# A change to a kernel

A Trainium2 kernel in raw Bass. Each change is traced through the code before it is run; then its result is given, and at the end why.

## The inputs

From the reference program:

~~~python
kernel_name = 'mk_adaln_d1_jaxref_r8_3d26af'
~~~

The reference program's inputs, by name, type and shape:

~~~text
L0_attn_x: float32 [32, 256, 128]
L0_attn_wq: float32 [128, 8, 128]
L0_attn_wk: float32 [128, 8, 128]
L0_attn_wv: float32 [128, 8, 128]
L0_attn_wo: float32 [8, 128, 128]
L0_ffn_Wr: float32 [128, 8]
L0_ffn_br: float32 [8]
L0_ffn_W1: float32 [8, 128, 512]
L0_ffn_b1: float32 [8, 512]
L0_ffn_W2: float32 [8, 512, 128]
L0_ffn_b2: float32 [8, 128]
L0_c: float32 [32, 128]
L0_wmod: float32 [128, 768]
~~~

## The kernel

This version passes the check below. Parts that the changes do not touch are left out, as marked.

~~~python
import math
from contextlib import ExitStack
import numpy as np
import concourse.bass as bass
from concourse import mybir
F32 = mybir.dt.float32
F16 = mybir.dt.float16
BF16 = mybir.dt.bfloat16
I32 = mybir.dt.int32
U32 = mybir.dt.uint32
ALU = mybir.AluOpType
ACT = mybir.ActivationFunctionType
AX = mybir.AxisListType
def adaln_block(nc, x, wq, wk, wv, wo, wr, br, w1, b1, w2, b2, c, wmod, rope_cos, rope_sin, out):
    NB, T, M = x.shape
    H, D = wq.shape[1], wq.shape[2]
    P = 128
    TT = T // P
    HD = H * D
    NU = 2 * TT
# ... lines 21 to 27 stand in the diff
    FC = F // P
    NTOK = NB * T
    NTT = NB * TT
# ... lines 31 to 38 left out
    LATE = 4
# ... lines 40 to 51 left out
    with ctx:
        phase = [ctx]
        def sb(name, shape, dt=F32):
            return phase[0].enter_context(nc.sbuf_tensor(name, shape, dt))
# ... lines 56 to 59 left out
        x_all = sb("x_all", [P, NB * TT, M])
# ... lines 61 to 75 left out
        mv2 = [sb(f"mv2{k}", [P, TT, 2]) for k in range(2)]
# ... lines 77 to 137 left out
        h_t = sb("h_t", [P, T])
        h_hi = [sb(f"h_hi{k}", [P, T], F16) for k in range(2)]
        h_lo = [sb(f"h_lo{k}", [P, T], F16) for k in range(2)]
        xn = sb("xn", [P, TT, M])
        den = sb("den", [P, 2, TT])
        ssq = [sb(f"ssq{k}", [P, NU * H]) for k in range(2)]
        bst = sb("bst", [P, TT, 6])
        mv = [sb(f"mv{k}", [P, TT, 2]) for k in range(2)]
        vx = sb("vx", [P, NCH])
        rms_eps = sb("rms_eps", [P, NU * H])
        ln_eps = sb("ln_eps", [P, TT])
        minus_half = sb("minus_half", [P, NCH])
        three_halves = sb("three_halves", [P, NCH])
        half_vx = sb("half_vx", [P, NCH])
        ln_vx = sb("ln_vx", [P, NCH])
# ... lines 153 to 158 stand in the diff
        top_l = sb("top_l", [P, TT, 8])
        lg_m = sb("lg_m", [P, TT, E])
        e_lg = sb("e_lg", [P, TT, E])
# ... lines 162 to 168 left out
        e_gap = sb("e_gap", [P, TT])
        w_den = sb("w_den", [P, TT])
        one_hot = sb("one_hot", [P, TT * K, E])
# ... lines 172 to 178 stand in the diff
        SC = [ps(f"scores{k}", [P, 512]) for k in range(2)]
        OP = [ps(f"pv{k}", [P, 512]) for k in range(2)]
        names = """w_in c_in wv_in const_in x_in0 x_in1 ga_in0 ga_in1 consts_ready ones_ready silu_done ct_done
# ... lines 182 to 192 stand in the diff
            back_in1 back_in2 back_in3 back_in4 back_in5 first_done mix_done gated sum_done out_stored0 out_stored1
            out_stored2 out_stored3 late_var late_guess late_root late_xn late_turned late_h2 late_logits late_max
            late_less late_exp late_back late_rows late_score late_gap late_tanh late_best late_which late_chosen
            late_counts late_prefix late_place late_tagged late_weights late_scattered""".split()
        S = {n: sem(n) for n in names}
        def wait(e, name, value):
            if isinstance(value, int) and value <= 0:
                return
            e.wait_ge(S[name], value)
        counted = {}
        def alone(e, name, value):
            if isinstance(value, int):
                wait(e, name, value)
            else:
                if e not in counted:
                    counted[e] = e.alloc_register("awaited")
                e.reg_mov(counted[e], value)
                e.wait_ge(S["consts_ready"], 1)
                e.wait_ge(S[name], counted[e])
# ... lines 212 to 222 left out
        STEPS = ONE_HOT
        SUMS = 3
# ... lines 225 to 230 stand in the diff
            e = n * E // 2 + h // 2
            staged, hi, lo = (k_t, w1_hi, w1_lo) if h % 2 == 0 else (q_t, w2_hi, w2_lo)
# ... lines 233 to 248 left out
        def entries(e, column, name="entry"):
# ... lines 250 to 254 left out
            def fetch(i):
                if i == NEARLY:
                    e.wait_ge(S["table_step"], TABLE_STEPS)
# ... lines 258 to 267 left out
        def _(sp):
            sp.dma_start(c_sb, c).then_inc(S["c_in"], 16)
            sp.dma_start(wmod_sb, wmod).then_inc(S["c_in"], 16)
            sp.dma_start(x_all[:, 0:TT, :], x[0].rearrange("(t p) m -> p t m", p=P)).then_inc(S["x_in0"], 16)
            sp.dma_start(x_all[:, TT:2 * TT, :], x[1].rearrange("(t p) m -> p t m", p=P)).then_inc(S["x_in1"], 16)
# ... lines 273 to 279 left out
            sp.dma_start(wr_sb[:, :], wr).then_inc(S["router_in"], 16)
            for t in range(TT):
                sp.dma_start(br_sb[:, t * E:(t + 1) * E], br.rearrange("(o e) -> o e", o=1))\
                    .then_inc(S["router_in"], 16)
            sp.dma_start(b_rows[0:E * FC, :], b1.rearrange("e (k p) -> (e k) p", p=P)).then_inc(S["b_in"], 16)
            sp.dma_start(b_rows[E * FC:E * FC + E, :], b2).then_inc(S["b_in"], 16)
            for k in range(2):
                mine = slice(k * E // 2, (k + 1) * E // 2)
                sp.dma_start(k_t[k][:, :, :].rearrange("c h t -> c (h t)").rearrange("c (e f) -> c e f", f=F),
# ... lines 289 to 295 stand in the diff
                    .then_inc(S["filled"], 16)
            sp.wait_ge(S["guard_done"], 4)
# ... lines 298 to 303 left out
            with sp.Fori(1, NB // 2) as half:
                for parity in range(2):
                    sp.wait_ge(S[f"x_in{parity}"], 16 * half)
                    sp.dma_start(x_all[:, bass.ds(half * (2 * TT) + parity * TT, TT), :],
                                 xv[:, bass.ds(half * (2 * TT) + parity * TT, TT), :])\
                        .then_inc(S[f"x_in{parity}"], 16)
            with sp.Fori(1, NB // 2) as half:
                for parity in range(2):
                    row = bass.ds(half * 2 + parity, 1)
# ... lines 313 to 318 left out
            sp.wait_ge(S["table_step"], EARLY_STEPS)
# ... lines 320 to 327 left out
        def _(pool):
# ... lines 329 to 337 left out
            pool.memset(before_bf[:, :], 0.0).then_inc(S["iota_done"], 1)
            pool.memset(filler[:, :, :], 0.0).then_inc(S["iota_done"], 1)
            pool.iota(token_at[:, :, :].rearrange("p (n g) j -> p n g j", g=GT),
                      pattern=[[P * GT * K, GROUPS], [K, GT], [1, K]], base=0, channel_multiplier=GT * K,
                      allow_small_or_imprecise_dtypes=True).then_inc(S["iota_done"], 1)
            pool.iota(iota_e[:, :], pattern=[[1, E]], base=0, channel_multiplier=0,
                      allow_small_or_imprecise_dtypes=True).then_inc(S["iota_done"], 1)
            pool.wait_ge(S["iota_done"], 2)
            pool.affine_select(out=before_bf[:, :], in_=before_bf[:, :], compare_op=ALU.is_ge, fill=1.0,
                               base=0, pattern=[[-1, P]], channel_multiplier=1).then_inc(S["iota_done"], 1)
            pool.memset(filler[:, :, M:RW], SKIP).then_inc(S["iota_done"], 1)
            pool.iota(base_e[:, :], pattern=[[REGION, E]], base=0, channel_multiplier=0,
                      allow_small_or_imprecise_dtypes=True).then_inc(S["iota_done"], 1)
            pool.memset(ones_e[:, :], 1.0).then_inc(S["iota_done"], 1)
            for size, entries in ((BIG, slice(0, NBIG)), (TILE, slice(NBIG, NENT))):
                some = entries.stop - entries.start
                pool.iota(entry_no[:, entries], pattern=[[1, some]], base=0, channel_multiplier=0,
                          allow_small_or_imprecise_dtypes=True).then_inc(S["iota_done"], 1)
                pool.iota(entry_row[:, entries], pattern=[[size, some]], base=0, channel_multiplier=0,
                          allow_small_or_imprecise_dtypes=True).then_inc(S["iota_done"], 1)
            for zero in (big_to[:, 0:1], small_to[:, 0:1], big_n[:, E:E + 1], early_n[:, E:E + 1], rest_n[:, E:E + 1]):
                pool.memset(zero, 0.0).then_inc(S["iota_done"], 1)
            pool.memset(ones_bf[:, :], 1.0).then_inc(S["iota_done"], 1)
            pool.memset(ones_row[:, :], 1.0).then_inc(S["iota_done"], 1)
# ... lines 362 to 375 stand in the diff
                _, X, A, B, C, R, N2, RT, ST = live
                other = 1 - parity
                def roots():
                    ssq_in, r = ssq[other], rr[other]
                    wait(pool, "guess_done", 2 * (n + 1))
                    wait(pool, "sq_done", cap(NU * H * n, NU * H * NB))
# ... lines 382 to 394 stand in the diff
                def newton():
                    r = rr[other]
                    wait(pool, "guess_done", 2 * (n + 2))
                    pool.tensor_tensor(out=correction[:, :], in0=guess[:, :], in1=guess[:, :], op=ALU.mult)\
                        .then_inc(S["newton_step"], 1)
                    wait(pool, "newton_step", 4 * (n + 1) + 2)
                    pool.tensor_tensor(out=correction[:, :], in0=correction[:, :], in1=half_vx[:, :], op=ALU.mult)\
                        .then_inc(S["newton_step"], 1)
                    wait(pool, "newton_step", 4 * (n + 1) + 3)
                    pool.tensor_tensor(out=correction[:, :], in0=correction[:, :], in1=three_halves[:, :], op=ALU.add)\
                        .then_inc(S["newton_step"], 1)
                    wait(pool, "newton_step", 4 * (n + 2))
                    wait(pool, "exp_done", cap(2 * H * (n - 2), 2 * H * NB))
                    wait(pool, "xn_ready", cap(TT * n, TT * NB))
# ... lines 409 to 414 stand in the diff
                    pool.tensor_tensor(out=roped[parity][:, u, heads], in0=roped[parity][:, u, heads],
                                       in1=rope_b[:, u % 2, heads], op=ALU.add).then_inc(S["add_done"], 1)
                def scale_queries(t):
                    wait(pool, "rr_done", n + 2)
                    wait(pool, "add_done", H * n)
                    v = roped[other][:, t, :].rearrange("p (h d) -> p h d", h=H)
                    r = rr[other][:, t * H:(t + 1) * H].rearrange("p (h o) -> p h o", o=1).to_broadcast([P, H, D])
                    pool.tensor_tensor(out=v, in0=v, in1=r, op=ALU.mult).then_inc(S["qs_done"], 1)
                def gated_residual():
                    b = n - 3
                    a = acc[other]
                    wait(pool, "acc_done", H * TT * (b + 1))
                    pool.wait_ge(S[f"ga_in{other}"], 16 * (half + (parity - 3) // 2 + 1))
                    pool.tensor_tensor(out=a[:, :, :], in0=a[:, :, :],
                                       in1=ga_b[other][:, :].rearrange("p (o m) -> p o m", o=1)
                                           .to_broadcast([P, TT, M]), op=ALU.mult).then_inc(S["x2_done"], 1)
                    xs = x_all[:, bass.ds(TT * b, TT), :]
                    wait(pool, "x2_done", 2 * b + 1)
                    pool.tensor_tensor(out=xs, in0=xs, in1=a[:, :, :], op=ALU.add).then_inc(S["x2_done"], 1)
                def scatter(t):
                    b = n - 6
                    alone(pool, "place_ready", b + 1)
                    alone(pool, "rows_tagged", b + 1)
                    for j in range(K):
                        at = place[parity][:, t * K + j:t * K + j + 1]
                        pool.indirect_dma_start(
                            out=x_rows, out_offset=bass.IndirectOffsetOnAxis(ap=at, axis=0),
# ... lines 442 to 444 left out
                if X or A or B or C or R or N2:
                    roots()
                if R:
                    gated_residual()
                if A:
# ... lines 450 to 455 stand in the diff
                    b = n - 6
                    wait(pool, "place_e_done", b + 1)
                    pe3 = place_e[:, :, :].rearrange("p t (o e) -> p t o e", o=1).to_broadcast([P, TT, K, E])
                    pool.tensor_tensor(out=place_k[:, :, :].rearrange("p (t j) e -> p t j e", j=K),
# ... lines 460 to 467 left out
                if RT:
                    b = n - 5
                    wait(pool, "route_step", STEPS * b + E_REC)
# ... lines 471 to 476 stand in the diff
                if ST:
                    b = n - 6
                    wait(pool, "first_weight", b + 1)
                    w = weights[:, bass.ds(TT * b, TT), :]
# ... lines 481 to 484 left out
                    add(4)
                if now:
# ... lines 487 to 498 stand in the diff
                    wait(pool, "gap_exp", b)
                    pool.tensor_tensor(out=gap[:, :].rearrange("p (t o) -> p t o", o=1), in0=top_s[:, :, 1:2],
                                       in1=top_s[:, :, 0:1], op=ALU.subtract).then_inc(S["gapped"], 1)
                if A:
                    add(6)
                if RT:
# ... lines 505 to 511 left out
                    pool.tensor_tensor(out=counts[parity][:, :], in0=counts[other][:, :], in1=chosen[:, 0, :],
# ... lines 513 to 528 left out
        def _(act):
# ... lines 530 to 538 left out
            nc.scalar.activation(roped[1][:, 1, :], UN[1][:, :], ACT.Copy, scale=WS).then_inc(S["wvo_scaled"], 1)
# ... lines 540 to 544 left out
            def body(half, parity, live):
                n = 2 * half + parity
                _, X, A, B, C, R, N2, RT, ST = live
                for h in range(H):
                    if C:
                        b = n - 2
                        g = H * b + h
                        if h == 0:
                            wait(act, "rr_done", b + 3)
# ... lines 554 to 558 left out
                        nc.scalar.activation(probs[:, h % NPR, 0:T], SC[h % 2][:, 0:T], ACT.Exp,
                                             scale=r[:, kc:kc + 1]).then_inc(S["exp_done"], 1)
                        nc.scalar.activation(probs[:, h % NPR, T:T + P], SC[h % 2][:, T:T + P], ACT.Exp,
                                             scale=r[:, kc + H:kc + H + 1]).then_inc(S["exp_done"], 1)
                    if isinstance(n, int) and n in (0, 1):
                        staged, hi, _ = expert_weights(n, h)
                        wait(act, f"w_ex_in{n}", 32)
                        nc.scalar.activation(hi, staged, ACT.Copy, scale=WS).then_inc(S["ex_hi_done"], 1)
                    if X and h == H_AT:
                        b = n + 1
                        wait(act, "tx_done", b + 1)
                        wait(act, "h_ready", b)
                        nc.scalar.activation(h_t[:, :], UN[1][:, 0:T], ACT.Identity,
                                             scale=mod_t[:, 1, bass.ds(b, 1)],
                                             bias=mod_t[:, 0, bass.ds(b, 1)]).then_inc(S["ht32_done"], 1)
# ... lines 574 to 581 left out
                    if A:
# ... lines 583 to 585 left out
                        if h == 0:
                            wait(act, "chain_done", SUMS * n + 1)
# ... lines 588 to 592 left out
                    if X and h == H_AT:
                        b = n + 1
                        wait(act, "ht32_done", b + 1)
                        wait(act, "vw_done", TT * (b - 1))
                        nc.scalar.activation(h_hi[1 - parity][:, :], h_t[:, :], ACT.Copy)\
                            .then_inc(S["hhi_done"], 1)
                    if B and h in TURNED:
# ... lines 600 to 603 left out
                        wait(act, "tr_done", NU * b + list(TURNED).index(h) + 1)
# ... lines 605 to 610 left out
                    if h == 1 and (X or A or B or C or R or N2):
                        wait(act, "chain_done", SUMS * (n + 2))
                        nc.scalar.activation(ln_vx[:, :], vx[:, :], ACT.Ln).then_inc(S["guess_done"], 1)
                        wait(act, "guess_done", 2 * (n + 1) + 1)
                        wait(act, "rr_done", n + 1)
                        nc.scalar.activation(guess[:, :], ln_vx[:, :], ACT.Exp, scale=-0.5)\
                            .then_inc(S["guess_done"], 1)
                    if B and h in VALUES:
                        b, t = n - 1, VALUES[h]
                        wait(act, "vw_done", TT * b + t + 1)
                        wait(act, "o_done", H * (b - 1))
# ... lines 622 to 627 stand in the diff
                        wait(act, "scored", b)
                        nc.scalar.activation(e_lg[:], lg_m[:], ACT.Exp).then_inc(S["route_exp"], 1)
                    if ST and h == 0:
# ... lines 631 to 634 left out
                    if N2 and h == H2_AT:
                        b = n - 4
                        wait(act, "h2t_done", b + 1)
# ... lines 638 to 641 left out
                        nc.scalar.activation(h2_late[:, b - LAST, :] if late else h2_t[:, :], UN[1][:, 0:T],
                                             ACT.Identity,
                                             scale=mod_t[:, 3, bass.ds(b, 1)],
                                             bias=mod_t[:, 2, bass.ds(b, 1)]).then_inc(S["h2t_copied"], 1)
            iterations(act, body)
        @block.vector
        def _(dve):
# ... lines 649 to 661 left out
            nc.vector.tensor_scalar(guard_a, guard_a, 1.0, None, ALU.subtract).then_inc(S["guard_done"], 1)
# ... lines 663 to 666 left out
            for k in range(2):
                nc.vector.scalar_tensor_tensor(out=wqk_lo[:, k * HD:(k + 1) * HD], in0=roped[0][:, k, :], scalar=WS,
                                               in1=wqk_hi[:, k * HD:(k + 1) * HD], op0=ALU.mult, op1=ALU.subtract)\
# ... lines 670 to 676 stand in the diff
                (5, 0): (TOP_S0, TOP_S1), (5, 1): (TOP_I0,), (5, 2): (TOP_I1,), (5, 3): (TOP_F,),
                (6, 1): (ONE_HOT,)}
            steps = [0]
            def link(ins):
                steps[0] += 1
                ins.then_inc(S["table_step"], 1)
                dve.wait_ge(S["table_step"], steps[0])
# ... lines 684 to 700 left out
            def early_rows():
                link(nc.vector.tensor_reduce(out=tile_e[:, 0:NEARLY], in_=behind[:, 0:NEARLY, :], op=ALU.add, axis=AX.X))
                link(nc.vector.tensor_tensor(out=behind[:, 0:NEARLY, :], in0=behind[:, 0:NEARLY, :],
                                             in1=by_entry(big_step[:, :], NEARLY), op=ALU.mult))
                link(nc.vector.tensor_reduce(out=tile_r[:, 0:NEARLY], in_=behind[:, 0:NEARLY, :], op=ALU.add, axis=AX.X))
            def early_table():
                nc.vector.tensor_tensor(out=table[:, 1, 0:NEARLY], in0=tile_r[:, 0:NEARLY], in1=entry_row[:, 0:NEARLY],
                                        op=ALU.add).then_inc(S["table_step"], 1)
                nc.vector.tensor_scalar(table[:, 0, 0:NEARLY], tile_e[:, 0:NEARLY], float(E - 1), None, ALU.min)\
                    .then_inc(S["table_step"], 1)
                nc.vector.tensor_scalar(table[:, 2, 0:NEARLY], tile_e[:, 0:NEARLY], float(E - 1), float(F), ALU.min,
                                        ALU.mult).then_inc(S["table_step"], 1)
            def body(half, parity, live, heads=H):
# ... lines 714 to 741 stand in the diff
                        own = alone if step in (TOP_S0, TOP_S1, TOP_I0, TOP_I1) else wait
                        own(dve, "route_step", at + k)
                    lg = OP[0][:, BESIDE:BESIDE + TT * E].rearrange("p (t e) -> p t e", t=TT)
                    if step in (TOP_L0, TOP_L1):
                        t = step - TOP_L0
                        if t == 0:
                            alone(dve, "rt_done", b + 1)
                        ins = nc.vector.max(top_l[:, t, :], lg[:, t, :])
                    elif step == LESS_TOP:
                        after(TOP_L1)
                        wait(dve, "route_exp", b)
                        ins = nc.vector.tensor_tensor(out=lg_m[:, :, :], in0=lg,
                                                      in1=top_l[:, :, 0:1].to_broadcast([P, TT, E]), op=ALU.subtract)
                    elif step == E_SUM:
                        wait(dve, "route_exp", b + 1)
                        ins = nc.vector.tensor_reduce(out=e_sum[:, :], in_=e_lg[:, :, :], op=ALU.add, axis=AX.X)
# ... lines 758 to 772 left out
                    elif step == ONE_HOT:
                        after(TOP_F)
                        wait(dve, "place_k_done", b)
                        ins = nc.vector.tensor_tensor(
                            out=one_hot[:, :, :],
                            in0=iota_e[:, :].rearrange("p (o e) -> p o e", o=1).to_broadcast([P, TT * K, E]),
                            in1=top_f[:, :, :].rearrange("p t (j o) -> p (t j) o", o=1)
                                .to_broadcast([P, TT * K, E]), op=ALU.is_equal)
# ... lines 781 to 784 left out
                def first_weight():
                    wait(dve, "w_den_done", n - 5)
                    nc.vector.reciprocal(weights[:, bass.ds(TT * (n - 6), TT), 0:1],
                                         w_den[:, :].rearrange("p (t o) -> p t o", o=1)).then_inc(S["first_weight"], 1)
                def place_e_step():
                    b = n - 6
                    wait(dve, "px_done", b + 1)
                    wait(dve, "place_k_done", b)
                    nc.vector.tensor_tensor(
# ... lines 794 to 806 stand in the diff
                    nc.vector.reciprocal(den[:, h % 2, :], o[:, :, D:D + 1].rearrange("p t o -> p (t o)"))\
                        .then_inc(S["den_done"], 1)
                def add_head(b, h, t):
                    g = H * b + h
                    a = acc[parity if h < H - 1 else other]
                    o = OP[h % 2][:, :].rearrange("p (t c) -> p t c", t=TT)
                    wait(dve, "den_done", g + 1)
                    if h == 0:
                        if t == 0:
                            wait(dve, "x2_done", 2 * (b - 1))
                        ins = nc.vector.tensor_scalar(a[:, t, :], o[:, t, 0:M], den[:, h % 2, t:t + 1], None,
                                                      ALU.mult)
                    else:
                        wait(dve, "acc_done", TT * (g - 1) + t + 1)
# ... lines 821 to 823 left out
                    ins.then_inc(S["acc_done"], 1)
# ... lines 825 to 832 left out
                for h in range(heads):
                    w, u, bank = 2 * NU * n + h, h // 2, h % 2
                    t = u % TT
                    heads = slice(bank * HH * D, (bank + 1) * HH * D)
                    adds, ended = (C, (n - 2, h - 1)) if h else (R, (n - 3, H - 1))
                    if adds:
                        denominators(*ended)
                    small(h, 0)
# ... lines 841 to 848 stand in the diff
                        nc.vector.tensor_tensor(
                            out=roped[parity][:, u, heads].rearrange("p (g c) -> p g c", c=D // 2),
                            in0=UN[0][:, heads].rearrange("p (g c) -> p g c", c=D // 2),
                            in1=cos_sb[:, t:t + 1, :].to_broadcast([P, 2 * HH, D // 2]),
# ... lines 853 to 869 left out
                    if isinstance(n, int) and n in (0, 1):
                        staged, hi, lo = expert_weights(n, h)
                        wait(dve, "ex_hi_done", H * n + h + 1)
                        nc.vector.scalar_tensor_tensor(out=lo, in0=staged, scalar=WS, in1=hi, op0=ALU.mult,
                                                       op1=ALU.subtract).then_inc(S["ex_split"], 1)
                    if isinstance(n, int) and n == NB:
# ... lines 876 to 880 left out
                            early_experts()
                        elif h == 6:
# ... lines 883 to 892 stand in the diff
                            if h == 4:
                                alone(dve, "x2_done", 2 * b + 2)
                                nc.vector.bn_stats(bst2[:, t, :], x_all[:, bass.ds(TT * b + t, 1), :]
# ... lines 896 to 901 stand in the diff
                        alone(dve, f"x_in{parity}", 16 * (half + 2))
                        wait(dve, "mv_done", TT * b)
                        for k in range(TT):
                            nc.vector.bn_stats(bst[:, k, :], x_all[:, bass.ds(TT * b + k, 1), :]
                                               .rearrange("p o m -> p (o m)")).then_inc(S["stat_done"], 1)
                    if L and h == 7:
                        for k in range(TT):
                            alone(dve, "stat_done", TT * (n + 2) + k + 1)
                            nc.vector.bn_aggr(mv[parity][:, k, :], bst[:, k, :]).then_inc(S["mv_done"], 1)
                if isinstance(n, int) and n == -1:
                    dve.wait_ge(S["wvo_hi_done"], 1)
                    nc.vector.tensor_tensor(out=wvo_lo[:, :], in0=roped[1][:, 1, :], in1=wvo_hi[:, :],
                                            op=ALU.subtract).then_inc(S["split_done"], 1)
                    dve.wait_ge(S["b_turned"], 1)
                    nc.vector.tensor_copy(b_t[:, :], OP[1][:, 0:E * FC + E]).then_inc(S["b_ready"], 1)
# ... lines 917 to 919 left out
        def _(pe):
# ... lines 921 to 927 left out
            for k, j in enumerate((2, 5)):
# ... lines 929 to 939 left out
            ins.then_inc(S["wvo_done"], 1)
            pe.wait_ge(S["b_in"], 32)
# ... lines 942 to 948 stand in the diff
                for k in range(0, w_hi.shape[1], 512):
                    for m, (a, w) in enumerate(((hi, w_hi), (hi, w_lo), (lo, w_hi))):
                        ins = nc.tensor.matmul(dst[:, k:k + 512], a, w[:, k:k + 512], start=(m == 0), stop=(m == 2))
                return ins
            def body(half, parity, live):
                n = 2 * half + parity
                _, X, A, B, C, _, N2, RT, ST = live
                other = 1 - parity
                def values_times_probs(b, h):
# ... lines 958 to 961 left out
                    wait(pe, "acc_done", TT * (g - 1))
# ... lines 963 to 968 left out
                for h in range(H):
# ... lines 970 to 972 left out
                    if C:
                        if h == 0:
                            wait(pe, "tr_copied", NU * (n - 1))
# ... lines 976 to 983 left out
                    if A:
                        w, u = 2 * NU * n + h, h // 2
                        t, kind = u % TT, u // TT
                        if h == 0:
                            wait(pe, "h_ready", n + 1)
# ... lines 989 to 992 left out
                        c0 = kind * HD + (h % 2) * HH * D
# ... lines 994 to 999 left out
                    if B and h in TURNED:
                        b, u = n - 1, TURNED[h]
                        if h == 1:
                            wait(pe, "tr_copied", NU * b + 1)
# ... lines 1004 to 1010 left out
                        elif h == Q_AT + 1:
                            wait(pe, "tr_copied", NU * b + TT + 1)
                        if u >= TT:
                            wait(pe, "add_done", 2 * (NU * b + u + 1))
# ... lines 1015 to 1075 left out
                    if ST and h == 2:
# ... lines 1077 to 1081 left out
                        both = counts[parity][:, :].rearrange("p (o e) -> p o e", o=1).to_broadcast([P, TT, E])
# ... lines 1083 to 1159 left out
        def _(sp):
            first_rows, fetch = entries(sp, 1)
            fetch(EARLY)
            def body(n, live):
                LOAD, _, _, _, _ = live
# ... lines 1165 to 1197 left out
        def _(pool):
# ... lines 1199 to 1228 left out
            def body(n, live):
                _, _, _, _, BACK = live
# ... lines 1231 to 1248 left out
        def _(act):
# ... lines 1250 to 1256 left out
            def late_h2():
                act.wait_ge(S["late_turned"], 1)
                for k in range(2):
                    b = NB - 2 + k
                    nc.scalar.activation(h2_late[:, LATE - 2 + k, :], RB[:, k * T:(k + 1) * T], ACT.Identity,
                                         scale=mod_t[:, 3, b:b + 1], bias=mod_t[:, 2, b:b + 1])\
# ... lines 1263 to 1275 left out
            def body(n, live):
                _, T1, UPW, _, BACK = live
                parity, other = n % 2, 1 - n % 2
# ... lines 1279 to 1295 left out
                if BACK and n - 2 < NBIG:
# ... lines 1297 to 1300 left out
                    nc.scalar.activation(y_cols[parity][:, cols], DN[:, cols], ACT.Identity,
                                         scale=1.0 / WS, bias=b_t[:, bass.ds(mine + E * FC, 1)])\
# ... lines 1303 to 1333 left out
            for n in range(GROUPS):
                act.wait_ge(S[f"back_in{n % CB}"], 16 * (n // CB + 1))
                wait(act, "mix_done", GT * (n - 1))
                for g in range(GT):
                    nc.scalar.activation(first[n % 2][:, g, :], back[n % CB][:, g, 0, :], ACT.Copy,
                                         scale=weight(n, g, 0)).then_inc(S["first_done"], 1)
# ... lines 1340 to 1346 left out
        def _(dve):
# ... lines 1348 to 1489 left out
            def all_experts():
# ... lines 1491 to 1495 left out
                link(nc.vector.tensor_reduce(out=tile_e[:, NEARLY:NENT], in_=behind_l[:, NEARLY:NENT, :], op=ALU.add,
                                             axis=AX.X))
# ... lines 1498 to 1501 left out
                link(nc.vector.tensor_reduce(out=tile_r[:, NEARLY:NENT], in_=behind_l[:, NEARLY:NENT, :], op=ALU.add,
                                             axis=AX.X))
# ... lines 1504 to 1515 left out
            def body(n, live):
                _, T1, UPW, _, BACK = live
                parity, other = n % 2, 1 - n % 2
# ... lines 1519 to 1603 left out
        def _(pe):
# ... lines 1605 to 1611 left out
            def late_logits():
                pe.wait_ge(S["late_h2"], 2)
                dst = RB[:, 0:LT * E]
                both = br_sb[:, :].rearrange("p (o e) -> p o e", o=1).to_broadcast([1, LATE, TT * E])
# ... lines 1616 to 1642 left out
            def body(n, live):
                _, T1, UPW, DOWN, BACK = live
                parity, other = n % 2, 1 - n % 2
# ... lines 1646 to 1723 left out
~~~

## The check

Each version is built for the chip and then run in the instruction-level simulator with its race detector on. The run must end, and the outputs must be finite and agree with the reference within bounds. A version can fail by a data race, a semaphore race, a deadlock, NaN or inf, wrong values, a read of memory that it has not written, or a refusal by the build. The simulator fills memory that was never written with NaN and refuses most reads of bytes that still belong to an earlier tile.

## Change 1, to the kernel above

~~~diff
--- before.py
+++ after.py
@@ -21,7 +21,8 @@
     LN_EPS, RMS_EPS = 1e-5, 1e-6
     WS = 64.0
     MASKED = -1e30
-    NCH = NU * H + 2 * TT
+    NLN = NU * H
+    NCH = NLN + 4 * TT
     E = wr.shape[1]
     K = 2
     F = w1.shape[2]
@@ -153,6 +154,7 @@
         guess = sb("guess", [P, NCH])
         correction = sb("correction", [P, NCH])
         rr = [sb(f"rr{k}", [P, NCH]) for k in range(2)]
+        off = [sb(f"off{k}", [P, 2 * TT]) for k in range(2)]
         xn2 = sb("xn2", [P, TT, M])
         rows = [sb("rows0", [P, K, TT, RW]), rows_kept]
         h2_t = sb("h2_t", [P, T])
@@ -172,7 +174,6 @@
         chosen = sb("chosen", [P, TT, E], BF16)
         place_e = sb("place_e", [P, TT, E])
         place_k = sb("place_k", [P, TT * K, E])
-        place_f = sb("place_f", [P, TT * K])
         place = [sb("place0", [P, TT * K], I32), place_kept]
         behind = squares[:, 0:NENT * E].rearrange("p (i e) -> p i e", e=E)
         UN = [ps(f"unit{k}", [P, 2 * 512]) for k in range(2)]
@@ -182,11 +183,11 @@
             ct_ready mod_done mod_copied guard_done mod_stored wvt_done wvt_ready wvo_done hi_done
             split_done wvo_scaled wvo_hi_done tx_done p_done tr_done vw_done s_done o_done ht32_done
             hhi_done h_ready sq_done ropea_done rope_done add_done qs_done tr_copied vals_ready exp_done
-            den_done acc_done x2_done stat_done mv_done chain_done guess_done newton_step rr_done xn_ready router_in
+            den_done acc_done x2_done stat_done mv_done chain_done guess_done newton_step rr_done off_done xn_ready router_in
             iota_done scattered0 scattered1 filled mv2_done stat2_done xn2_done
             rows_copied h2t_done h2t_copied rt_done h2_back route_step route_exp px_done count_done
             scored gapped gap_exp w_den_done first_weight chose counted_a counted second_weight rows_tagged place_e_done place_k_done
-            place_f_done place_ready table_step tail_filled0 tail_filled1 gates_in b_turned b_ready w_ex_in0 w_ex_in1
+            place_ready table_step tail_filled0 tail_filled1 gates_in b_turned b_ready w_ex_in0 w_ex_in1
             ex_hi_done ex_split b_in tile_in0 tile_in1 tile_in2 tile_in3 tile_in4 tile_in5
             places_ready t_done x_hi_done x_split up_done gelu_done hid_hi_done hid_split down_done y_cols_done back_done y_step
             y_stored0 y_stored1 y_stored2 y_stored3 y_stored4 y_stored5 back_in0
@@ -225,6 +226,7 @@
         TURNED = {0: 2, 1: 3, 5: 0, 6: 1}
         VALUES = {2: 0, 3: 1}
         H_AT, Q_AT, H2_AT = 4, 5, 7
+        XN_AT, XN2_AT = 3, 6
         BESIDE = 3 * P + 8
         HH = H // 2
         def expert_weights(n, h):
@@ -289,7 +291,7 @@
                              w1[mine].rearrange("e c f -> c e f")).then_inc(S[f"w_ex_in{k}"], 16)
                 sp.dma_start(q_t[k][:, :, :].rearrange("c h t -> c (h t)").rearrange("c (g m) -> c g m", m=M),
                              w2[mine].rearrange("e (j p) m -> p (e j) m", p=P)).then_inc(S[f"w_ex_in{k}"], 16)
-            sp.wait_ge(S["iota_done"], 24)
+            sp.wait_ge(S["iota_done"], 26)
             for k in range(SPARE):
                 r0 = E * REGION + k * TILE
                 sp.dma_start(x_rows[r0:r0 + TILE, :].rearrange("(p s) c -> p s c", p=P), filler[:, :, :])\
@@ -362,14 +364,15 @@
             pool.memset(counts[0][:, :], 0.0).then_inc(S["iota_done"], 1)
             pool.memset(rms_eps[:, :], WS * WS * RMS_EPS * D).then_inc(S["iota_done"], 1)
             pool.memset(ln_eps[:, :], LN_EPS).then_inc(S["iota_done"], 1)
-            pool.memset(minus_half[:, :], -0.5).then_inc(S["iota_done"], 1)
-            pool.memset(three_halves[:, :], 1.5).then_inc(S["iota_done"], 1)
+            for columns, sign in ((slice(0, NLN + 2 * TT), 1.0), (slice(NLN + 2 * TT, NCH), -1.0)):
+                pool.memset(minus_half[:, columns], -0.5 * sign).then_inc(S["iota_done"], 1)
+                pool.memset(three_halves[:, columns], 1.5 * sign).then_inc(S["iota_done"], 1)
             for k in range(2):
                 pool.memset(mv2[k][:, :, :], 1.0).then_inc(S["ones_ready"], 1)
                 pool.memset(vals[k][:, :, :, D:VW], 1.0).then_inc(S["ones_ready"], 1)
                 pool.memset(ssq[k][:, :], 1.0).then_inc(S["ones_ready"], 1)
                 pool.memset(mv[k][:, :, :], 1.0).then_inc(S["ones_ready"], 1)
-            pool.wait_ge(S["iota_done"], 24)
+            pool.wait_ge(S["iota_done"], 26)
             pool.wait_ge(S["ones_ready"], 8)
             def body(half, parity, live):
                 n = 2 * half + parity
@@ -382,13 +385,15 @@
                     pool.tensor_tensor(out=vx[:, 0:NU * H], in0=ssq_in[:, :], in1=rms_eps[:, :], op=ALU.add)\
                         .then_inc(S["chain_done"], 1)
                     wait(pool, "mv_done", cap(TT * (n + 2), TT * NB))
-                    pool.tensor_tensor(out=vx[:, NU * H:NU * H + TT],
-                                       in0=mv[other][:, :, 1:2].rearrange("p t o -> p (t o)"), in1=ln_eps[:, :],
-                                       op=ALU.add).then_inc(S["chain_done"], 1)
+                    both = vx[:, NLN:NCH].rearrange("p (s k t) -> p s k t", s=2, k=2)
+                    eps = ln_eps[:, :].rearrange("p (o t) -> p o t", o=1).to_broadcast([P, 2, TT])
+                    pool.tensor_tensor(out=both[:, :, 0, :],
+                                       in0=mv[other][:, :, 1:2].rearrange("p t o -> p o t").to_broadcast([P, 2, TT]),
+                                       in1=eps, op=ALU.add).then_inc(S["chain_done"], 1)
                     wait(pool, "mv2_done", TT * (n - 3))
-                    pool.tensor_tensor(out=vx[:, NU * H + TT:NCH],
-                                       in0=mv2[parity][:, :, 1:2].rearrange("p t o -> p (t o)"), in1=ln_eps[:, :],
-                                       op=ALU.add).then_inc(S["chain_done"], 1)
+                    pool.tensor_tensor(out=both[:, :, 1, :],
+                                       in0=mv2[parity][:, :, 1:2].rearrange("p t o -> p o t").to_broadcast([P, 2, TT]),
+                                       in1=eps, op=ALU.add).then_inc(S["chain_done"], 1)
                     wait(pool, "chain_done", SUMS * (n + 2))
                     pool.tensor_tensor(out=half_vx[:, :], in0=vx[:, :], in1=minus_half[:, :], op=ALU.mult)\
                         .then_inc(S["newton_step"], 1)
@@ -409,6 +414,13 @@
                     wait(pool, "xn2_done", TT * (n - 5))
                     pool.tensor_tensor(out=r[:, :], in0=correction[:, :], in1=guess[:, :], op=ALU.mult)\
                         .then_inc(S["rr_done"], 1)
+                def offsets():
+                    wait(pool, "rr_done", n + 2)
+                    for k, stats in enumerate((mv[other], mv2[parity])):
+                        c0 = NLN + (2 + k) * TT
+                        pool.tensor_tensor(out=off[other][:, k * TT:(k + 1) * TT],
+                                           in0=stats[:, :, 0:1].rearrange("p t o -> p (t o)"),
+                                           in1=rr[other][:, c0:c0 + TT], op=ALU.mult).then_inc(S["off_done"], 1)
                 def add(h):
                     u, heads = h // 2, slice(h % 2 * HH * D, (h % 2 + 1) * HH * D)
                     wait(pool, "rope_done", 2 * NU * n + h + 1)
@@ -450,6 +462,7 @@
                     add(1)
                 if X or A or B or C or R or N2:
                     newton()
+                    offsets()
                 if B:
                     scale_queries(0)
                 if ST:
@@ -471,6 +484,12 @@
                     pool.tensor_tensor(out=score[:, :, :], in0=e_lg[:, :, :],
                                        in1=e_rec[:, :].rearrange("p (t o) -> p t o", o=1).to_broadcast([P, TT, E]),
                                        op=ALU.mult).then_inc(S["scored"], 1)
+                if X:
+                    b = n + 1
+                    wait(pool, "hhi_done", b + 1)
+                    wait(pool, "vw_done", TT * (b - 1))
+                    pool.tensor_tensor(out=h_lo[other][:, :], in0=h_t[:, :], in1=h_hi[other][:, :], op=ALU.subtract)\
+                        .then_inc(S["h_ready"], 1)
                 now = ST and not (isinstance(n, int) and n - 6 == LAST - 1)
                 if now:
                     scatter(0)
@@ -487,12 +506,6 @@
                     scatter(1)
                 if A:
                     add(5)
-                if X:
-                    b = n + 1
-                    wait(pool, "hhi_done", b + 1)
-                    wait(pool, "vw_done", TT * (b - 1))
-                    pool.tensor_tensor(out=h_lo[other][:, :], in0=h_t[:, :], in1=h_hi[other][:, :], op=ALU.subtract)\
-                        .then_inc(S["h_ready"], 1)
                 if RT:
                     b = n - 5
                     wait(pool, "route_step", STEPS * b + TOP_S1)
@@ -622,6 +635,24 @@
                         nc.scalar.activation(vals[1 - parity][:, t, :, 0:D],
                                              UN[1][:, :].rearrange("p (h c) -> p h c", h=H), ACT.Copy,
                                              scale=1.0 / WS).then_inc(S["vals_ready"], 1)
+                    if X and h == XN_AT:
+                        b = n + 1
+                        wait(act, "off_done", 2 * (n + 2))
+                        wait(act, "tx_done", b)
+                        for t in range(TT):
+                            nc.scalar.activation(xn[:, t, :], x_all[:, bass.ds(TT * b + t, 1), :]
+                                                 .rearrange("p o m -> p (o m)"), ACT.Identity,
+                                                 scale=rr[1 - parity][:, NLN + t:NLN + t + 1],
+                                                 bias=off[1 - parity][:, t:t + 1]).then_inc(S["xn_ready"], 1)
+                    if N2 and h == XN2_AT:
+                        b = n - 4
+                        wait(act, "off_done", 2 * (n + 2))
+                        wait(act, "h2t_done", b)
+                        for t in range(TT):
+                            nc.scalar.activation(xn2[:, t, :], x_all[:, bass.ds(TT * b + t, 1), :]
+                                                 .rearrange("p o m -> p (o m)"), ACT.Identity,
+                                                 scale=rr[1 - parity][:, NLN + TT + t:NLN + TT + t + 1],
+                                                 bias=off[1 - parity][:, TT + t:TT + t + 1]).then_inc(S["xn2_done"], 1)
                     if RT and h == 3:
                         b = n - 5
                         wait(act, "route_step", STEPS * b + LESS_TOP)
@@ -670,7 +701,7 @@
                     .then_inc(S["split_done"], 1)
             dve.wait_ge(S["ones_ready"], 8)
             dve.wait_ge(S["const_in"], 32)
-            dve.wait_ge(S["iota_done"], 24)
+            dve.wait_ge(S["iota_done"], 26)
             dve.wait_ge(S["router_in"], 16 * (TT + 1))
             ROUTE = {
                 (1, 0): (TOP_L0, TOP_L1), (1, 1): (LESS_TOP,), (3, 3): (E_SUM,), (3, 4): (E_REC,),
@@ -714,28 +745,6 @@
                 n = 2 * half + parity
                 L, X, A, _, C, R, N2, RT, ST = live
                 other = 1 - parity
-                r = rr[other]
-                def normalise():
-                    if X:
-                        b = n + 1
-                        wait(dve, "rr_done", b + 1)
-                        wait(dve, "tx_done", b)
-                        for t in range(TT):
-                            nc.vector.tensor_scalar(xn[:, t, :], x_all[:, bass.ds(TT * b + t, 1), :]
-                                                    .rearrange("p o m -> p (o m)"), mv[other][:, t, 0:1],
-                                                    r[:, NU * H + t:NU * H + t + 1], ALU.subtract, ALU.mult)\
-                                .then_inc(S["xn_ready"], 1)
-                def normalise2():
-                    if N2:
-                        b = n - 4
-                        wait(dve, "rr_done", n + 2)
-                        wait(dve, "h2t_done", b)
-                        for t in range(TT):
-                            c0 = NU * H + TT + t
-                            nc.vector.tensor_scalar(xn2[:, t, :], x_all[:, bass.ds(TT * b + t, 1), :]
-                                                    .rearrange("p o m -> p (o m)"), mv2[parity][:, t, 0:1],
-                                                    r[:, c0:c0 + 1], ALU.subtract, ALU.mult)\
-                                .then_inc(S["xn2_done"], 1)
                 def route(b, step):
                     at = STEPS * b
                     def after(k):
@@ -794,13 +803,11 @@
                         out=place_e[:, :, :], in0=OP[1][:, BESIDE:BESIDE + TT * E].rearrange("p (t e) -> p t e", t=TT),
                         in1=base_e[:, :].rearrange("p (o e) -> p o e", o=1).to_broadcast([P, TT, E]), op=ALU.add)\
                         .then_inc(S["place_e_done"], 1)
-                def place_f_step():
+                def place_step():
                     wait(dve, "place_k_done", n - 5)
-                    nc.vector.tensor_reduce(out=place_f[:, :], in_=place_k[:, :, :], op=ALU.add, axis=AX.X)\
-                        .then_inc(S["place_f_done"], 1)
-                def place_i_step():
-                    wait(dve, "place_f_done", n - 5)
-                    nc.vector.tensor_copy(place[parity][:, :], place_f[:, :]).then_inc(S["place_ready"], 1)
+                    with nc.allow_low_precision(reason="row numbers: whole numbers below 2**24"):
+                        nc.vector.tensor_reduce(out=place[parity][:, :], in_=place_k[:, :, :], op=ALU.add,
+                                                axis=AX.X).then_inc(S["place_ready"], 1)
                 def denominators(b, h):
                     wait(dve, "o_done", H * b + h + 1)
                     o = OP[h % 2][:, :].rearrange("p (t c) -> p t c", t=TT)
@@ -841,8 +848,7 @@
                     if ST and h == 2:
                         place_e_step()
                     if ST and h == 3:
-                        place_f_step()
-                        place_i_step()
+                        place_step()
                     if A:
                         wait(dve, "sq_done", HH * (w + 1))
                         wait(dve, "tr_done", NU * (n - 1))
@@ -883,10 +889,6 @@
                             early_rows()
                         elif h == 7:
                             early_table()
-                    if h == 2:
-                        normalise()
-                    if h == 3:
-                        normalise2()
                     if R and h in (4, 5):
                         b = n - 3
                         for t in range(TT):
@@ -896,6 +898,7 @@
                                                    .rearrange("p o m -> p (o m)")).then_inc(S["stat2_done"], 1)
                             else:
                                 alone(dve, "stat2_done", TT * b + t + 1)
+                                alone(dve, "off_done", 2 * (n + 1))
                                 nc.vector.bn_aggr(mv2[other][:, t, :], bst2[:, t, :]).then_inc(S["mv2_done"], 1)
                     if L and h == 6:
                         b = n + 2
@@ -942,7 +945,7 @@
             nc.tensor.transpose(OP[1][:, 0:E * FC + E], b_rows, ident[0:E * FC + E, 0:E * FC + E]).then_inc(S["b_turned"], 1)
             pe.wait_ge(S["wvo_scaled"], 1)
             pe.wait_ge(S["ones_ready"], 8)
-            pe.wait_ge(S["iota_done"], 24)
+            pe.wait_ge(S["iota_done"], 26)
             pe.wait_ge(S["router_in"], 16 * (TT + 1))
             pe.wait_ge(S["mod_copied"], 3)
             def split_product(dst, hi, lo, w_hi, w_lo):
~~~

### Trace

1. The hunks, in order.
 - `NCH` becomes `NLN + 4 * TT`. With H=8, TT=2 and NU=4, `NLN`=32 and `NCH` goes from 36 to 40.
 - New `off[2]`, [P, 4] each. `place_f` and `place_f_done` go; `off_done` arrives.
 - `XN_AT, XN2_AT = 3, 6`.
 - `iota_done` 24 → 26 on SP, Pool, Vector and PE; the `minus_half` and `three_halves` memsets split by sign.
 - `roots()` writes both copies of the variances; `offsets()` is new; the Pool `h_lo` subtraction moves earlier.
 - ACT now writes `xn` and `xn2`; Vector's `normalise` and `normalise2` go.
 - `place_step` reduces straight to int32. `bn_aggr` into `mv2` gains a wait on `off_done`.

2. `iota_done`. The printed increments are: four before the wait for 2; `affine_select` 5; `filler` 6; `base_e` 7; `ones_e` 8; four entry iotas 12; five zeros 17; `ones_bf` 18; `ones_row` 19; `counts` 20; `rms_eps` 21; `ln_eps` 22. Two memsets made 24, and four now make 26. The constant agrees, and all four printed waiters moved with it.

3. Is every column of `vx` written before ACT's Ln reads it? `both` covers columns 32..39 as (s, k, t). `both[:, :, 0, :]` writes 32, 33, 36, 37, and `both[:, :, 1, :]` writes 34, 35, 38, 39. The other instruction writes 0..31. The shapes are [P, 2, 2] on all operands, all in SBUF, as Pool requires. There are still three increments, matching `SUMS = 3`.

4. The sign. For columns 36..39 `minus_half` is +0.5 and `three_halves` is -1.5, so the correction is 0.5·v·g² − 1.5, and times g it is −r. `offsets` takes `c0 = NLN + (2 + k) * TT`, that is 36 for `mv` and 38 for `mv2`: mean·(−r). ACT computes scale·x + bias with `rr` column 32+t, or 34+t for `xn2`: x·r − mean·r. That is the old value up to fp32 rounding.

5. Counts of `off_done`. The first live pass is n=-1 (X with b=0); `newton` there brings `rr_done` to 1 = n+2, and `offsets` brings `off_done` to 2 = 2(n+2). At n=5 it stands at 14, and ACT asks 14. `newton` and `offsets` share one condition, which holds without a gap up to the last N2. At n=-1, `mv2` holds the memset 1.0 under `ones_ready`, so nothing unwritten is read.

6. Does reuse of `rr[other]` and `off[other]` outrun ACT's readers? Pass n rewrites what pass n-2 wrote. The readers at n-2 are `xn` for b=n-1, leaving `xn_ready` at TT·n, and `xn2` for b=n-6, leaving `xn2_done` at TT·(n-5). `newton` waits exactly `cap(TT * n, TT * NB)` and `TT * (n - 5)`, and `offsets` follows it through the wait on `rr_done`. Those two waits close it.

7. Pool now reads `mv2` means after the roots. Vector at pass n writes `mv2[other]`; the last reader was `offsets` of pass n-1, reading `mv2[parity]` of that pass, the same buffer. Its count then is 2(n+1), and `alone(dve, "off_done", 2 * (n + 1))` asks that. The first R is n=3, wanting 8, which pass 2 supplies.

8. `mv` has no such wait, so can `bn_aggr(mv[parity])` at pass n, h=7, overtake `offsets` of n-1? With n≥0 and L live, A is live. Vector has then waited on `sq_done`, which follows PE's product for batch n. PE waits `h_ready` n+1, which follows `hhi_done`, then `ht32_done`, then `tx_done`, which PE cannot reach before `xn_ready`. ACT issued `xn` only after `off_done` 2(n+1). So the overwrite is ordered behind the read. At n=-1 it writes `mv[1]`, which only the memset touched.

9. `x_all` under ACT. For `xn`, batch n+1's load is waited on by Vector before `bn_stats`; `mv_done` carries it to Pool and `off_done` to ACT. For `xn2`, Pool's own residual add for n-4 came a pass earlier: `x2_done`, `stat2_done`, `mv2_done`, then the roots. The later residual write to batch n+1 comes at pass n+4, after Pool's `xn_ready` waits. PE's reads of the old `xn` and `xn2` are covered by ACT's `tx_done` b and `h2t_done` b, the same values the removed Vector code asked.

10. The Vector waits removed with `normalise` and `normalise2` were `rr_done`, `tx_done` and `h2t_done`. They fed only the normalisation, apart from orderings inherited through them; steps 7 and 8 cover the two buffers concerned.

11. Can ACT at h=3 block on Pool while Pool needs ACT? Pool before `offsets` needs guesses from ACT h=1, ropes for heads 0 and 1, and `acc_done` of batch n-3, which Vector finishes in h=0. None needs ACT past h=3. PE's transposes of `xn` stand in lines left out; ACT takes their result at `H_AT` = 4, after its own h=3 work.

12. The moved `h_lo` waits for `hhi_done`, ACT h=4, and now stands before `add(4)`, `add(5)` and both scatters. Does ACT h=4 need any of those? Its square at h=4 needs PE's product 4, whose half of UN[0] was last used by unit 2 on Vector. `rope_b[:, u % 2, heads]` has two slots, so Vector needs `add(4)` only in the next pass. Vector h=3 needs `place_k_done`, which Pool gives before the moved block. `vw_done` TT·n comes from PE h=2, 3. No cycle appears.

13. ACT at h=6 waits `off_done` (already given) and `h2t_done` for the previous batch. The result is taken at `H2_AT` = 7. Two neighbouring ACT instructions write different `t` rows, and no one-engine read-after-write is left bare.

14. `place_step` sums one nonzero per row into int32. The Vector engine computes in fp32, exact below 2^24 as the Trainium skill's VectorE page states, so row numbers survive. `allow_low_precision` encloses the narrow output. `place_ready` still rises once per batch. Any use of `place_f` in omitted lines cannot be seen.

15. ACT's Identity with `rr` and `off` as [P, 1] operands is legal: the skill's ScalarE page gives scale and bias as per-partition pointers. SBUF growth is about 150 bytes per partition.

16. Weighing: no printed line leads to a fault. The riskiest new access is Pool's late read of the means. `alone(dve, "off_done", 2 * (n + 1))` closes it for `mv2`, and the `xn_ready` → `h_ready` → `sq_done` chain closes it for `mv`. What remains is the int32 reduction at the build and the unseen PE placement. The forecast is that the version passes.

Verdict before the run: it passes the check (chance of passing: 82 in 100).

### Result

The version passed the check.

## Why change 1 passed

A near version was refused by the build:

~~~text
ValueError: Not accumulating in float32! This might be a precision bug. Fix or silence `with nc.allow_low_precision(reason=...):`
  line 920, in _: iterations(dve, body)
  line 217, in iterations: body(n // 2, n % 2, live(n))
  line 851, in body: place_step()
  line 809, in place_step: nc.vector.tensor_reduce(out=place[parity][:, :], in_=place_k[:, :, :], op=ALU.add, axis=AX.X)\
~~~

From that version to this one:

~~~diff
--- before.py
+++ after.py
@@ -746,5 +746,4 @@
                 L, X, A, _, C, R, N2, RT, ST = live
                 other = 1 - parity
-                r = rr[other]
                 def route(b, step):
                     at = STEPS * b
@@ -807,6 +806,7 @@
                 def place_step():
                     wait(dve, "place_k_done", n - 5)
-                    nc.vector.tensor_reduce(out=place[parity][:, :], in_=place_k[:, :, :], op=ALU.add, axis=AX.X)\
-                        .then_inc(S["place_ready"], 1)
+                    with nc.allow_low_precision(reason="row numbers: whole numbers below 2**24"):
+                        nc.vector.tensor_reduce(out=place[parity][:, :], in_=place_k[:, :, :], op=ALU.add,
+                                                axis=AX.X).then_inc(S["place_ready"], 1)
                 def denominators(b, h):
                     wait(dve, "o_done", H * b + h + 1)
~~~

The easiest place to break was the new `place_step`. The old kernel summed `place_k` into the float32 tile `place_f` and converted it with `tensor_copy`. The changed code adds straight into `place[parity]`, whose printed half is declared `I32`. Outside `allow_low_precision`, the builder refuses this add reduction, whose output is not float32. That reading comes from its message, "Not accumulating in float32! This might be a precision bug", which names `place_step` and its `tensor_reduce`. The near version had the same reduction bare. This version encloses it in `with nc.allow_low_precision(reason="row numbers: whole numbers below 2**24")`, and the build goes through.

The stated reason fits the printed code. `place_k` appears to carry at most one non-zero entry per row, through `one_hot`; the operands of that product and the sizes that bound the row numbers stand in lines left out. The skill's VectorE page gives fp32 arithmetic, exact for integers below 2^24. `place_ready` still rises once per batch and `place_f_done` is gone from the printed lines, so the scatter's wait keeps its count.

The other new risk is `offsets`, which reads the means after the roots. For `mv2` the added `alone(dve, "off_done", 2 * (n + 1))` holds back the overwrite: at n=3 it asks 8, which pass 2 supplies. What would happen without that wait is not run, and no chip run is shown.

The trace in hindsight. The forecast was right. Step 14 decided it: `allow_low_precision` "encloses the narrow output", the one line the near version lacked. Steps 6, 7 and 8 close the reuse of `rr`, `off`, `mv2` and `mv`, and their counts hold when recomputed. Step 6 says that two waits close it, but it passes over a further ACT reader: the Exp of batch n-3, in pass n-1, takes its scale from `r`, which by its `rr_done` wait appears to be the same `rr` buffer. The unchanged `exp_done` wait in `newton` covers that read.

Step 12 is false in one detail: "last used by unit 2". With `u = h // 2`, head 4 is unit 2 itself; the previous user of that bank, `bank = h % 2`, is head 2, which is unit 1. The conclusion stands.

Steps 11 and 12 lean on ACT and PE lines left out, and step 14 on unseen uses of `place_f`. The result settles the doubt left in step 16, the int32 reduction at the build, and shows that no deadlock occurs in the simulator.

To carry over. When an add reduction's output is moved from a float32 tile to an integer one, check that `allow_low_precision` encloses the instruction, and that the sums really stay below 2^24, since the Vector engine computes in fp32.
